# A change to a kernel

A Trainium2 kernel in Tile for eight cores. Each change is traced through the code before it is run; then its result is given, and at the end why.

## The inputs

From the reference program:

~~~python
kernel_name = 'mk_conv_preact_d2_conv_nchw384_25aa02'
def setup_float32(seed: int = 0):
    np.random.seed(seed)
    _w = jnp.asarray
    def _rec_inputs():
        import jax
        import jax.numpy as jnp
        _gk = jax.random.key(0)
        x = -0.0001538 + 1 * jax.random.normal(jax.random.fold_in(_gk, 1), (4, 384, 64, 64), jnp.float32)
        return x
    x = _rec_inputs()
    def _L0_conv_setup():
        import jax, jax.numpy as jnp
        import numpy as np
        DIM = 384
        D_STATE = 16
        D_CONV = 4
        EXPAND = 2
        D_INNER = EXPAND * DIM
        DT_RANK = DIM // 16
        B_SZ, H_SP, W_SP = (4, 64, 64)
        def _silu(v):
            return v * jax.nn.sigmoid(v)
        key = jax.random.key(0)
        ks = jax.random.split(key, 12)
        s = lambda k, shape, scale: jax.random.normal(k, shape, dtype=jnp.float32) * scale
        x = jax.random.normal(ks[0], (B_SZ, DIM, H_SP, W_SP), dtype=jnp.float32)
        inputs = {'x': x, 'ln_w': jnp.ones((DIM,), jnp.float32), 'ln_b': jnp.zeros((DIM,), jnp.float32), 'in_proj_w': s(ks[1], (2 * D_INNER, DIM), DIM ** (-0.5)), 'conv_w': s(ks[2], (D_INNER, 1, D_CONV), D_CONV ** (-0.5)), 'conv_b': s(ks[3], (D_INNER,), 0.02), 'x_proj_w': s(ks[4], (DT_RANK + 2 * D_STATE, D_INNER), D_INNER ** (-0.5)), 'dt_w': s(ks[5], (D_INNER, DT_RANK), DT_RANK ** (-0.5)), 'dt_b': s(ks[6], (D_INNER,), 0.5) - 4.0, 'A_log': jnp.log(jnp.broadcast_to(jnp.arange(1, D_STATE + 1, dtype=jnp.float32), (D_INNER, D_STATE))), 'D': jnp.ones((D_INNER,), jnp.float32), 'out_proj_w': s(ks[7], (DIM, D_INNER), D_INNER ** (-0.5))}
        return inputs
    _L0_conv_all = _L0_conv_setup()
    _L0_conv_in = {k: v for k, v in _L0_conv_all.items() if k in ('ln_w', 'ln_b', 'in_proj_w', 'conv_w', 'conv_b', 'x_proj_w', 'dt_w', 'dt_b', 'A_log', 'D', 'out_proj_w', )}
    del _L0_conv_all
    def _L1_conv_setup():
        import jax, jax.numpy as jnp
        import numpy as np
        K, P, S, HEADS = (3, 1, 2, 12)
        key = jax.random.key(0)
        ks = jax.random.split(key, 6)
        B, C, H, W = (8, 384, 64, 64)
        k4h = K ** 4 * HEADS
        return {'x': jax.random.normal(ks[0], (B, C, H, W), jnp.float32), 'attn_w': jax.random.normal(ks[1], (k4h, C), jnp.float32) * 0.02, 'attn_b': jnp.zeros((k4h,), jnp.float32), 'conv_w': jax.random.normal(ks[2], (K * K * C, C), jnp.float32) * np.sqrt(2.0 / (K * K * C)), 'proj_w': jax.random.normal(ks[3], (C, C), jnp.float32) * 0.02, 'proj_b': jnp.zeros((C,), jnp.float32)}
    _L1_conv_all = _L1_conv_setup()
    _L1_conv_in = {k: v for k, v in _L1_conv_all.items() if k in ('attn_w', 'attn_b', 'conv_w', 'proj_w', 'proj_b', )}
    del _L1_conv_all
    return {
        "x": x,
        "L0_conv_ln_w": _L0_conv_in["ln_w"],
        "L0_conv_ln_b": _L0_conv_in["ln_b"],
        "L0_conv_in_proj_w": _L0_conv_in["in_proj_w"],
        "L0_conv_conv_w": _L0_conv_in["conv_w"],
        "L0_conv_conv_b": _L0_conv_in["conv_b"],
        "L0_conv_x_proj_w": _L0_conv_in["x_proj_w"],
        "L0_conv_dt_w": _L0_conv_in["dt_w"],
        "L0_conv_dt_b": _L0_conv_in["dt_b"],
        "L0_conv_A_log": _L0_conv_in["A_log"],
        "L0_conv_D": _L0_conv_in["D"],
        "L0_conv_out_proj_w": _L0_conv_in["out_proj_w"],
        "L1_conv_attn_w": _L1_conv_in["attn_w"],
        "L1_conv_attn_b": _L1_conv_in["attn_b"],
        "L1_conv_conv_w": _L1_conv_in["conv_w"],
        "L1_conv_proj_w": _L1_conv_in["proj_w"],
        "L1_conv_proj_b": _L1_conv_in["proj_b"],
    }
def setup_inputs():
    return {k: jnp.asarray(v).astype(jnp.bfloat16) for k, v in setup_float32(0).items()}
~~~

## The kernel

This version passes the check below. Parts that the changes do not touch are left out, as marked.

~~~python
import numpy as np
import concourse.bass as bass
from concourse import mybir
from concourse.kernels.custom_comms import collective
BF = mybir.dt.bfloat16
F32 = mybir.dt.float32
ALU = mybir.AluOpType
ACT = mybir.ActivationFunctionType
AX = mybir.AxisListType
ET = mybir.EngineType
T = 512
NCH = 8
NS = 16
HEADS = 12
PAIRS = [[0, 1], [2, 3], [4, 5], [6, 7]]
# ... lines 16 to 27 left out
def kernel(tc, ins, outs):
    nc = tc.nc
    out = outs[0]
    sync = nc.sync
    V, S, G, PE = nc.vector, nc.scalar, nc.gpsimd, nc.tensor
    pid = sync.partition_id()
    hb = pid % 2
    c = np.arange(384)
    gm = (c[:, None] // 12 == c[None, :] // 12).astype(np.float32)
    gmask_d = nc.inline_tensor(gm.reshape(3, 128, 384), name="gmask")
    ident_d = nc.inline_tensor(_bf16(np.eye(128)), name="identc")
    flag = np.zeros((2, 128, 4), np.float32)
    flag[0, :, 0] = 1.0
    flag[1, :, 1] = 1.0
    flag[0, :, 2] = 1.0
    flag[1, :8, 2] = 1.0
    flag_d = nc.inline_tensor(flag, name="flagc")
# ... lines 45 to 50 stand in the diff
    projT_d = nc.dram_tensor("projT_d", [128, 3, 384], BF, kind="Internal")
    im = np.zeros((128, 14), np.float32)
    for i in range(14):
        im[9 * i:9 * i + 9, i] = 1.0
    imask_d = nc.inline_tensor(im, name="imaskc")
    v_d = nc.dram_tensor("v_d", [544, 9, 384], BF, kind="Internal")
    at_d = nc.dram_tensor("at_d", [544, 9, 108], BF, kind="Internal")
    gat_d = [nc.dram_tensor(f"gat{t}_d", [128, 8, 1536], BF, kind="Internal") for t in range(4)]
    X1_d = nc.dram_tensor("x1pad", [384, 68 * 64], BF, kind="Internal")
    with tc.sbuf_pool(name="keep", bufs=1) as keep:
        ident = keep.tile([128, 128], BF, name="ident")
        sync.dma_start(out=ident[:], in_=ident_d[:, :])
        flags = keep.tile([128, 4], F32, name="flags")
        sync.dma_start(out=flags[:], in_=flag_d[bass.ds(hb, 1), :, :].rearrange("a p f -> p (a f)"))
        ones_col = keep.tile([128, 1], BF, name="ones_col")
        V.memset(ones_col[:], 1.0)
# ... lines 67 to 72 left out
        st2 = keep.tile([128, 3, NCH, 6], F32, name="st2")
        def gn_coeffs(pool, psum, mv, tag):
# ... lines 75 to 78 left out
            V.tensor_tensor(sq[:], mv[:, :, 0], mv[:, :, 0], ALU.mult)
            V.tensor_copy(e[:, :, 0], mv[:, :, 0])
            V.tensor_tensor(e[:, :, 1], mv[:, :, 1], sq[:], ALU.add)
            gp = psum.tile([128, 512], F32, name="m")
            for ct in range(3):
                for kt in range(3):
                    PE.matmul(gp[:, 2 * ct:2 * ct + 2], gmask[:, kt, 128 * ct:128 * ct + 128], e[:, kt, :],
                              start=(kt == 0), stop=(kt == 2))
            g = pool.tile([128, 3, 2], F32, name=f"g_{tag}")
            V.tensor_scalar(g[:].rearrange("p a b -> p (a b)"), gp[:, 0:6], 1.0 / 12.0, None, ALU.mult)
            var = pool.tile([128, 3], F32, name=f"var_{tag}")
            V.tensor_tensor(sq[:], g[:, :, 0], g[:, :, 0], ALU.mult)
# ... lines 91 to 93 left out
            S.activation(std[:], var[:], ACT.Sqrt, bias=epsc[:])
            s = pool.tile([128, 3], F32, name=f"s_{tag}")
            V.reciprocal(s[:], std[:])
            b = pool.tile([128, 3], F32, name=f"b_{tag}")
            V.tensor_tensor(b[:], g[:, :, 0], s[:], ALU.mult)
            V.tensor_scalar(b[:], b[:], -1.0, None, ALU.mult)
            return s, b
        with tc.sbuf_pool(name="mw", bufs=1) as mw:
            inT = mw.tile([128, 3, 1152], BF, name="inT")
            wb = mw.tile([128, 9], F32, name="wb")
            xpT = mw.tile([128, 6, 56], BF, name="xpT")
            dtT = mw.tile([24, 384], BF, name="dtT")
            outT = mw.tile([128, 3, 384], BF, name="outT")
            cdiag = mw.tile([128, 6, 4, 128], BF, name="cdiag")
            convb = mw.tile([128, 6], F32, name="convb")
            dtb = mw.tile([128, 3], F32, name="dtb")
            aneg = mw.tile([128, 3, NS], F32, name="aneg")
            ddiag = mw.tile([128, 3, 128], BF, name="ddiag")
# ... lines 112 to 121 stand in the diff
                sync.dma_start(out=lnb[:], in_=ins["L0_conv_ln_b"].rearrange("(t p) -> p t", p=128))
                lnw32 = pw.tile([128, 3], F32, name="lnw32")
                V.tensor_copy(lnw32[:], lnw[:])
                wn = pw.tile([128, 9, 384], BF, name="wn")
                W = ins["L0_conv_in_proj_w"]
                for i, off in enumerate((hb * 384, (1 - hb) * 384, 768 + hb * 384)):
                    sync.dma_start(out=wn[:, 3 * i:3 * i + 3, :],
                                   in_=W[bass.ds(off, 384), :].rearrange("(t p) c -> p t c", p=128))
                xpn = pw.tile([56, 2, 384], BF, name="xpn")
                for i, off in enumerate((hb * 384, (1 - hb) * 384)):
                    sync.dma_start(out=xpn[:, i, :], in_=ins["L0_conv_x_proj_w"][:, bass.ds(off, 384)])
                cwn = pw.tile([128, 6, 4], BF, name="cwn")
                cbn = pw.tile([128, 6], BF, name="cbn")
                for i, off in enumerate((hb * 384, (1 - hb) * 384)):
                    sync.dma_start(out=cwn[:, 3 * i:3 * i + 3, :],
                                   in_=ins["L0_conv_conv_w"][bass.ds(off, 384), 0, :].rearrange("(t p) k -> p t k", p=128))
                    sync.dma_start(out=cbn[:, 3 * i:3 * i + 3],
                                   in_=ins["L0_conv_conv_b"][bass.ds(off, 384)].rearrange("(t p) -> p t", p=128))
                dtn = pw.tile([128, 3, 24], BF, name="dtn")
                sync.dma_start(out=dtn[:], in_=ins["L0_conv_dt_w"].rearrange("(t p) r -> p t r", p=128))
                dtbn = pw.tile([128, 3], BF, name="dtbn")
                sync.dma_start(out=dtbn[:], in_=ins["L0_conv_dt_b"].rearrange("(t p) -> p t", p=128))
                aln = pw.tile([128, 3, NS], BF, name="aln")
                sync.dma_start(out=aln[:], in_=ins["L0_conv_A_log"].rearrange("(t p) n -> p t n", p=128))
                dn = pw.tile([128, 3], BF, name="dn")
                sync.dma_start(out=dn[:], in_=ins["L0_conv_D"].rearrange("(t p) -> p t", p=128))
                on = pw.tile([128, 3, 384], BF, name="on")
                sync.dma_start(out=on[:], in_=ins["L0_conv_out_proj_w"].rearrange("(t p) d -> p t d", p=128))
                g_all = pw.tile([128, 3, 4096], BF, name="g_all")
                for ct in range(3):
                    for q in range(2):
                        sync.dma_start(out=g_all[:, ct, 2048 * q:2048 * q + 2048],
                                       in_=xin[ct, :, 2048 * q:2048 * q + 2048])
                st1 = pw.tile([128, 3, 8, 6], F32, name="st1")
                mv1 = pw.tile([128, 3, 2], F32, name="mv1")
                for ct in range(3):
                    for q in range(8):
                        V.bn_stats(st1[:, ct, q, :], g_all[:, ct, 512 * q:512 * q + 512])
                    V.bn_aggr(mv1[:, ct, :], st1[:, ct, :, :].rearrange("p a b -> p (a b)"))
                s1, b1 = gn_coeffs(pw, pps, mv1, "l0")
                V.tensor_copy(sb1[:, 0:3], s1[:])
                V.tensor_copy(sb1[:, 3:6], b1[:])
                gsq = pw.tile([128, 3, 4096], BF, name="gsq")
                for q in range(4):
                    sl = slice(1024 * q, 1024 * q + 1024)
                    for ct in range(3):
                        V.tensor_scalar(g_all[:, ct, sl], g_all[:, ct, sl], s1[:, ct:ct + 1], b1[:, ct:ct + 1], ALU.mult, ALU.add)
                        if ct == 2:
                            G.tensor_tensor(gsq[:, ct, sl], g_all[:, ct, sl], g_all[:, ct, sl], ALU.mult)
                        else:
                            S.activation(gsq[:, ct, sl], g_all[:, ct, sl], ACT.Square)
                lnp = pps.tile([128, 512], F32, name="m")
                for tb in range(32):
                    sl = slice(128 * tb, 128 * tb + 128)
                    for w, src in ((0, g_all), (1, gsq)):
                        for kt in range(3):
                            PE.matmul(lnp[:, 32 * w + tb:32 * w + tb + 1], src[:, kt, sl], ones_col[:],
                                      start=(kt == 0), stop=(kt == 2))
                mu = pw.tile([128, 64], F32, name="mu")
                V.tensor_scalar(mu[:], lnp[:, 0:64], 1.0 / 384.0, None, ALU.mult)
                mu2 = pw.tile([128, 32], F32, name="mu2")
                V.tensor_tensor(mu2[:], mu[:, 0:32], mu[:, 0:32], ALU.mult)
                V.tensor_tensor(mu2[:], mu[:, 32:64], mu2[:], ALU.subtract)
                V.tensor_scalar(mu2[:], mu2[:], 0.0, None, ALU.max)
                sd = pw.tile([128, 32], F32, name="sd")
                S.activation(sd[:], mu2[:], ACT.Sqrt, bias=epsc[:])
                V.reciprocal(mu2[:], sd[:])
                V.tensor_copy(rstd[:], mu2[:])
                wT = pw.tile([128, 3, 1152], BF, name="wT")
                wS = pw.tile([128, 3, 1152], BF, name="wS")
                for ct in range(3):
                    for a, b in ((0, 5), (5, 9)):
                        tp = pps.tile([128, 1024], BF, name="m")
                        for et in range(a, b):
                            PE.transpose(tp[:, 128 * (et - a):128 * (et - a) + 128], wn[:, et, 128 * ct:128 * ct + 128], ident[:])
                        S.copy(wT[:, ct, 128 * a:128 * b], tp[:, 0:128 * (b - a)])
                    V.tensor_scalar(wS[:, ct, :], wT[:, ct, :], lnw32[:, ct:ct + 1], None, ALU.mult)
                wbp = pps.tile([128, 512], F32, name="m")
                for et in range(9):
                    for ct in range(3):
                        PE.matmul(wbp[:, et:et + 1], wT[:, ct, 128 * et:128 * et + 128], lnb[:, ct:ct + 1],
                                  start=(ct == 0), stop=(ct == 2))
                V.tensor_copy(wb[:], wbp[:, 0:9])
                for e0 in range(0, 1152, 384):
                    cm = pps.tile([128, 512], F32, name="m")
                    for ct in range(3):
                        PE.matmul(cm[:, 0:384], onesm[:], wS[:, ct, e0:e0 + 384], start=(ct == 0), stop=(ct == 2))
                    for ct in range(3):
                        V.scalar_tensor_tensor(inT[:, ct, e0:e0 + 384], cm[:, 0:384], -1.0 / 384.0, wS[:, ct, e0:e0 + 384],
                                               ALU.mult, ALU.add)
                tp = pps.tile([128, 1024], BF, name="m")
                for i in range(6):
                    PE.transpose(tp[:, 64 * i:64 * i + 56], xpn[:, i // 3, 128 * (i % 3):128 * (i % 3) + 128], ident[0:56, 0:56])
                V.tensor_copy(xpT[:], tp[:, 0:384].rearrange("p (a b) -> p a b", b=64)[:, :, 0:56])
                tp = pps.tile([128, 1024], BF, name="m")
                for j in range(3):
                    PE.transpose(tp[0:24, 128 * j:128 * j + 128], dtn[:, j, :], ident[:])
                V.tensor_copy(dtT[:], tp[0:24, 0:384])
                for j in range(3):
                    tp = pps.tile([128, 1024], BF, name="m")
                    for ct in range(3):
                        PE.transpose(tp[:, 128 * ct:128 * ct + 128], on[:, ct, 128 * j:128 * j + 128], ident[:])
                    V.tensor_copy(outT[:, j, :], tp[:, 0:384])
                cw32 = pw.tile([128, 6, 4], F32, name="cw32")
                V.tensor_copy(cw32[:], cwn[:])
                V.tensor_copy(convb[:], cbn[:])
                V.tensor_copy(dtb[:], dtbn[:])
                d32 = pw.tile([128, 3], F32, name="d32")
                V.tensor_copy(d32[:], dn[:])
                for i in range(6):
                    for k in range(4):
                        V.tensor_scalar(cdiag[:, i, k, :], ident[:], cw32[:, i, k:k + 1], None, ALU.mult)
                for j in range(3):
                    V.tensor_scalar(ddiag[:, j, :], ident[:], d32[:, j:j + 1], None, ALU.mult)
                S.activation(aneg[:], aln[:], ACT.Exp)
# ... lines 237 to 448 stand in the diff
            projT = la.tile([128, 3, 384], BF, name="projT")
            attnT = la.tile([128, 3, 972], BF, name="attnT")
            convT = la.tile([128, 3, 9, 384], BF, name="convT")
            xf = la.tile([128, 3, 35, 64], BF, name="xf")
            xn = la.tile([128, 3, 35, 66], BF, name="xn")
            o_all = la.tile([128, 3, 9, 544], BF, name="o_all")
            projb = la.tile([128, 3], BF, name="projb")
            projb32 = la.tile([128, 3], F32, name="projb32")
            ab = la.tile([1, 972], BF, name="abload")
            attnb = la.tile([1, 972], BF, name="attnb")
            pooled = la.tile([128, 3, 17, 32], BF, name="pooled")
            imask = la.tile([128, 14], F32, name="imask")
            G.memset(xn[:], 0.0)
            S.dma_start(out=attnT[:], in_=attnT_d[:, :, :])
            for k in range(9):
                (sync, S)[k % 2].dma_start(out=convT[:, :, k, :], in_=convT_d[k])
            S.dma_start(out=projT[:], in_=projT_d[:, :, :])
            S.dma_start(out=ab[:], in_=ins["L1_conv_attn_b"].rearrange("(o f) -> o f", o=1))
            S.dma_start(out=projb[:], in_=ins["L1_conv_proj_b"].rearrange("(t p) -> p t", p=128))
            S.dma_start(out=imask[:], in_=imask_d[:, :])
# ... lines 469 to 471 left out
            for ct in range(3):
                V.bn_aggr(mv2[:, ct, :], st2[:, ct, :, :].rearrange("p a b -> p (a b)"))
            sync.dma_start(out=xf[:].rearrange("p t r w -> p t (r w)"),
                           in_=X1_d.rearrange("(t p) f -> p t f", p=128)[:, :, bass.ds(hb * 2048, 35 * 64)])
            with tc.psum_pool(name="lps0", bufs=2) as lps0:
                s2, b2 = gn_coeffs(la, lps0, mv2, "l1")
            for r0, r1 in ((0, 9), (9, 35)):
                for ct in range(3):
                    V.tensor_scalar(xn[:, ct, r0:r1, 1:65], xf[:, ct, r0:r1, :], s2[:, ct:ct + 1], b2[:, ct:ct + 1],
                                    ALU.mult, ALU.add)
                if r0 == 0:
                    V.tensor_scalar(xn[:, :, 0, :], xn[:, :, 0, :], flags[:, 1:2], None, ALU.mult)
                a0, a1 = (0, 4) if r0 == 0 else (4, 17)
                for ct in range(3):
                    t1 = lwk.tile([128, 13, 64], BF, name="t1")
                    V.tensor_tensor(t1[:, 0:a1 - a0, :], xn[:, ct, 1 + 2 * a0:1 + 2 * a1:2, 1:65],
                                    xn[:, ct, 2 + 2 * a0:2 + 2 * a1 - 1:2, 1:65], ALU.add)
                    V.tensor_tensor(pooled[:, ct, a0:a1, :], t1[:, 0:a1 - a0, 0:64:2], t1[:, 0:a1 - a0, 1:64:2], ALU.add)
            pf = pooled[:].rearrange("p t r w -> p t (r w)")
            with (
                tc.psum_pool(name="psl", bufs=1) as psl,
                tc.psum_pool(name="psv", bufs=2) as psv,
                tc.psum_pool(name="pso", bufs=2) as pso,
                tc.psum_pool(name="psq", bufs=2) as psq,
                tc.collective(replica_groups=[list(range(8))], shared_outs=[g_[:, :, :] for g_ in gat_d], sems=4) as cc,
            ):
                scale = float(32 ** -0.5)
                def vconv(tl):
                    r0, nr = 4 * tl, (4 if tl < 4 else 1)
                    m = 32 * nr
                    vt = lwk.tile([128, 9, 384], BF, name="vt")
                    for q in range(9):
                        ki, kj = q // 3, q % 3
                        p = psv.tile([128, 512], F32, name="v")
                        for ct in range(3):
                            for r in range(nr):
                                PE.matmul(p[32 * r:32 * r + 32, 0:384], xn[:, ct, 2 * (r0 + r) + ki, kj:kj + 63:2],
                                          convT[:, ct, q, :], start=(ct == 0), stop=(ct == 2),
                                          tile_position=(0, 32 * r), skip_group_check=True)
# ... lines 511 to 538 left out
                    at = lwk.tile([128, 9, 108], BF, name="at")
# ... lines 540 to 555 left out
                def mix(tl, vg, ag):
# ... lines 557 to 563 left out
                    for gg in range(ng):
# ... lines 565 to 572 left out
                        src = op[:, :, 0:9 * np_].rearrange("c t (i p) -> c t p i", p=9)
                        S.copy(o_all[:, :, :, g0:g0 + np_], src)
                def project(rb):
                    fin = lwk.tile([128, 3, 512], BF, name="fin")
                    m0 = 4 * rb
                    for ot in range(3):
                        p = psq.tile([128, 8, 64], F32, name="q")
                        mms = []
                        for ki in (1, 2, 0):
                            for kj in (1, 2, 0):
                                for ct in range(3):
# ... lines 584 to 586 left out
                                    if kj == 1:
                                        dst = p[:, ra:8:2, 0:64:2]
                                    elif kj == 2:
                                        dst = p[:, ra:8:2, 1:64:2]
                                    else:
                                        rhs = rhs[:, :, 1:32]
                                        dst = p[:, ra:8:2, 1:62:2]
# ... lines 594 to 599 left out
                    return cc.remote_dma_broadcast_einops(
                        gat_d[rb].rearrange("p r f -> p r f"), fin[:].rearrange("p t f -> p (t f)"),
                        remote_sem=cc.sems[rb], repeat="R p f -> S p R f")
                def store(rb, inc):
                    cc.wait_inc(cc.sems[rb], inc, acquire=[gat_d[rb][:, :, :]])
                    for b in range(4):
                        for hh in range(2):
                            r0 = 32 * hh + 8 * rb
# ... lines 608 to 614 left out
                for tl in range(5):
# ... lines 616 to 618 left out
                    nxt = regroup(tl + 1) if tl < 4 else None
# ... lines 620 to 626 left out
~~~

## The check

Each version is built for the chip and then run in the instruction-level simulator with its race detector on. The run must end, and the outputs must be finite and agree with the reference within bounds. A version can fail by a data race, a semaphore race, a deadlock, NaN or inf, wrong values, a read of memory that it has not written, or a refusal by the build. The simulator fills memory that was never written with NaN and refuses most reads of bytes that still belong to an earlier tile. Tile gives a tile its slot at its first write; tiles of one tag take their slots in the order in which the code first writes them, while other ready work may be reordered; a deadlock over slots is found when the kernel is built.

## Change 1, to the kernel above

~~~diff
--- before.py
+++ after.py
@@ -45,6 +45,7 @@
     xin = ins["x"][0].rearrange("(t p) h w -> t p (h w)", p=128)
     P_d = [nc.dram_tensor(f"part{k}", [384, T], BF, kind="Internal") for k in range(NCH)]
     R_d = [nc.dram_tensor(f"red{k}", [384, T], BF, kind="Internal") for k in range(NCH)]
+    D_d = [nc.dram_tensor(f"bdiag{h}", [128, 4, 128, 8], BF, kind="Internal") for h in range(2)]
     C_d = [nc.dram_tensor(f"cst{k}", [NS, T], BF, kind="Internal") for k in range(NCH)]
     attnT_d = nc.dram_tensor("attnT_d", [128, 3, 972], BF, kind="Internal")
     convT_d = nc.dram_tensor("convT_d", [9, 128, 3, 384], BF, kind="Internal")
@@ -112,10 +113,12 @@
             fident = mw.tile([128, 128], BF, name="fident")
             sb1 = mw.tile([128, 6], F32, name="sb1")
             rstd = mw.tile([128, 32], BF, name="rstd")
-            maskI = mw.tile([128, 128, 4], BF, name="maskI")
-            V.tensor_copy(maskI[:], ident[:].unsqueeze(2).to_broadcast([128, 128, 4]))
             V.tensor_scalar(fident[:], ident[:], flags[:, 0:1], None, ALU.mult)
             with tc.sbuf_pool(name="pw", bufs=1) as pw, tc.psum_pool(name="pps", bufs=4) as pps:
+                zd = pw.tile([128, 4096], BF, name="zd")
+                G.memset(zd[:], 0.0)
+                for h in range(2):
+                    nc.gpsimd.dma_start(out=D_d[h].rearrange("p a b n -> p (a b n)"), in_=zd[:])
                 lnw = pw.tile([128, 3], BF, name="lnw")
                 sync.dma_start(out=lnw[:], in_=ins["L0_conv_ln_w"].rearrange("(t p) -> p t", p=128))
                 lnb = pw.tile([128, 3], BF, name="lnb")
@@ -237,212 +240,272 @@
                 V.tensor_scalar(aneg[:], aneg[:], -1.0, None, ALU.mult)
             with (
                 tc.sbuf_pool(name="ma", bufs=2) as ma,
-                tc.sbuf_pool(name="ms", bufs=3) as ms,
+                tc.sbuf_pool(name="ms", bufs=1) as ms,
                 tc.psum_pool(name="psb", bufs=3) as psb,
                 tc.psum_pool(name="psy", bufs=1) as psy,
                 tc.psum_pool(name="psm", bufs=2) as psm,
             ):
-                state = {}
+                LA = 11
+                SL = 3 * NS
+                state = [dict() for _ in range(NCH)]
                 hs = [[mw.tile([128, T], BF, name=f"h{j}_{n}") for n in range(NS)] for j in range(3)]
-                xbprev = {}
-                def l1_weights():
+                xbt = mw.tile([128, 6, T + 4], BF, name="xbt")
+                V.memset(xbt[:], 0.0)
+                later = []
+                def weight_pieces():
                     aw = ins["L1_conv_attn_w"].rearrange("(hp q) c -> q hp c", q=9)
                     for q in range(9):
-                        t = ma.tile([128, 384], BF, name="wload")
-                        sync.dma_start(out=t[0:108, :], in_=aw[q])
-                        tp = psm.tile([128, 1024], BF, name="m")
-                        for ct in range(3):
-                            PE.transpose(tp[:, 128 * ct:128 * ct + 108], t[0:108, 128 * ct:128 * ct + 128], ident[0:108, 0:108])
-                        w = ma.tile([128, 3, 128], BF, name="wst")
-                        S.mul(w[:, :, 0:108], tp[:, 0:384].rearrange("p (a b) -> p a b", b=128)[:, :, 0:108], 0.25)
-                        sync.dma_start(out=attnT_d[:, :, 108 * q:108 * q + 108], in_=w[:, :, 0:108])
-                        yield
+                        yield aw[q], 108, attnT_d[:, :, 108 * q:108 * q + 108], 0.25
                     for k in range(9):
                         for ot in range(3):
-                            t = ma.tile([128, 384], BF, name="wload")
                             r0 = 384 * k + 128 * ot
-                            sync.dma_start(out=t[:], in_=ins["L1_conv_conv_w"][r0:r0 + 128, :])
-                            tp = psm.tile([128, 1024], BF, name="m")
-                            for ct in range(3):
-                                PE.transpose(tp[:, 128 * ct:128 * ct + 128], t[:, 128 * ct:128 * ct + 128], ident[:])
-                            w = ma.tile([128, 3, 128], BF, name="wst")
-                            S.copy(w[:].rearrange("p a b -> p (a b)"), tp[:, 0:384])
-                            sync.dma_start(out=convT_d[k, :, :, 128 * ot:128 * ot + 128], in_=w[:])
-                            yield
+                            yield ins["L1_conv_conv_w"][r0:r0 + 128, :], 128, convT_d[k, :, :, 128 * ot:128 * ot + 128], 1.0
                     for ot in range(3):
-                        t = ma.tile([128, 384], BF, name="wload")
-                        sync.dma_start(out=t[:], in_=ins["L1_conv_proj_w"][128 * ot:128 * ot + 128, :])
-                        tp = psm.tile([128, 1024], BF, name="m")
-                        for ct in range(3):
-                            PE.transpose(tp[:, 128 * ct:128 * ct + 128], t[:, 128 * ct:128 * ct + 128], ident[:])
+                        yield (ins["L1_conv_proj_w"][128 * ot:128 * ot + 128, :], 128,
+                               projT_d[:, :, 128 * ot:128 * ot + 128], 1.0)
+                pieces = weight_pieces()
+                def weight_piece():
+                    nxt = next(pieces, None)
+                    if nxt is None:
+                        return
+                    src, rows, dst, scale = nxt
+                    t = ma.tile([128, 384], BF, name="wload")
+                    sync.dma_start(out=t[0:rows, :], in_=src)
+                    tp = psm.tile([128, 1024], BF, name="m")
+                    for ct in range(3):
+                        PE.transpose(tp[:, 128 * ct:128 * ct + rows], t[0:rows, 128 * ct:128 * ct + 128], ident[0:rows, 0:rows])
+                    def evac():
                         w = ma.tile([128, 3, 128], BF, name="wst")
-                        S.copy(w[:].rearrange("p a b -> p (a b)"), tp[:, 0:384])
-                        sync.dma_start(out=projT_d[:, :, 128 * ot:128 * ot + 128], in_=w[:])
-                        yield
-                def phase_a(k):
-                    t0 = T * k
-                    d = {}
-                    state[k] = d
-                    rp = psm.tile([128, 512], F32, name="m")
-                    for tb in range(4):
-                        col = 4 * k + tb
-                        PE.matmul(rp[:, 128 * tb:128 * tb + 128], rstd[:, col:col + 1].to_broadcast([128, 128]), ident[:],
-                                  start=True, stop=True)
-                    rb = ma.tile([128, T], BF, name="rb")
-                    S.copy(rb[:], rp[:])
-                    xo = ma.tile([128, 3, T], BF, name="xo")
-                    sync.dma_start(out=xo[:], in_=xin[:, :, t0:t0 + T].rearrange("t p f -> p t f"))
-                    d["xo"] = xo
-                    xr = ma.tile([128, 3, T], BF, name="xr", bufs=1)
-                    for ct in range(3):
-                        V.tensor_scalar(xr[:, ct, :], xo[:, ct, :], sb1[:, ct:ct + 1], sb1[:, 3 + ct:4 + ct], ALU.mult, ALU.add)
-                    V.tensor_tensor(xr[:], xr[:], rb[:].unsqueeze(1).to_broadcast([128, 3, T]), ALU.mult)
-                    yield
-                    xb = []
-                    for i in range(6):
+                        S.mul(w[:, :, 0:rows], tp[:, 0:384].rearrange("p (a b) -> p a b", b=128)[:, :, 0:rows], scale)
+                        sync.dma_start(out=dst, in_=w[:, :, 0:rows])
+                    later.append(evac)
+                def feed(kc):
+                    d = state[kc]
+                    t0 = T * kc
+                    items = []
+                    def load():
+                        d["xo"] = ma.tile([128, 3, T], BF, name="xo")
+                        sync.dma_start(out=d["xo"][:], in_=xin[:, :, t0:t0 + T].rearrange("t p f -> p t f"))
+                        d["xr"] = ma.tile([128, 3, T], BF, name="xr", bufs=1)
+                        rp = psm.tile([128, 512], F32, name="m")
+                        for tb in range(4):
+                            col = 4 * kc + tb
+                            PE.matmul(rp[:, 128 * tb:128 * tb + 128], rstd[:, col:col + 1].to_broadcast([128, 128]), ident[:],
+                                      start=True, stop=True)
+                        def evac():
+                            d["rb"] = ma.tile([128, T], BF, name="rb", bufs=1)
+                            S.copy(d["rb"][:], rp[:])
+                        later.append(evac)
+                    items.append((0, load))
+                    def norm(ct):
+                        V.tensor_scalar(d["xr"][:, ct, :], d["xo"][:, ct, :], sb1[:, ct:ct + 1], sb1[:, 3 + ct:4 + ct], ALU.mult, ALU.add)
+                        V.tensor_tensor(d["xr"][:, ct, :], d["xr"][:, ct, :], d["rb"][:], ALU.mult)
+                    for ct in range(3):
+                        items.append((3 + ct, lambda ct=ct: norm(ct)))
+                    def tail():
+                        V.tensor_copy(xbt[:, :, 1:4], xbt[:, :, T + 1:T + 4])
+                    items.append((6, tail))
+                    def inp(i):
                         p = psm.tile([128, 512], F32, name="m")
                         for ct in range(3):
-                            PE.matmul(p[:], inT[:, ct, 128 * i:128 * i + 128], xr[:, ct, :], start=(ct == 0), stop=(ct == 2))
-                        xt = ma.tile([128, T], BF, name=f"xb{i}")
-                        S.activation(xt[:], p[:], ACT.Identity, bias=wb[:, i:i + 1])
-                        xb.append(xt)
-                        if i % 2:
-                            yield
-                    xc = []
+                            PE.matmul(p[:], inT[:, ct, 128 * i:128 * i + 128], d["xr"][:, ct, :], start=(ct == 0), stop=(ct == 2))
+                        return p
+                    def inproj(i):
+                        p = inp(i)
+                        later.append(lambda: S.activation(xbt[:, i, 4:T + 4], p[:], ACT.Identity, bias=wb[:, i:i + 1]))
                     for i in range(6):
+                        items.append((7 + i, lambda i=i: inproj(i)))
+                    d["xc"] = [None] * 6
+                    def conv(i):
                         p = psm.tile([128, 512], F32, name="m")
-                        prev = xbprev.get(i)
-                        mms = []
-                        for kk in (3, 2, 1, 0):
-                            s = 3 - kk
-                            mms.append((p[:, s:T], cdiag[:, i, kk, :], xb[i][:, 0:T - s]))
-                            if s and prev is not None:
-                                mms.append((p[:, 0:s], cdiag[:, i, kk, :], prev[:, T - s:T]))
-                        for n_, (o_, l_, r_) in enumerate(mms):
-                            PE.matmul(o_, l_, r_, start=(n_ == 0), stop=(n_ == len(mms) - 1), skip_group_check=True)
-                        xct = ma.tile([128, T], BF, name=f"xc{i}", bufs=2 if i < 3 else 1)
-                        S.activation(xct[:], p[:], ACT.Silu, bias=convb[:, i:i + 1])
-                        xc.append(xct)
+                        for kk in range(4):
+                            PE.matmul(p[:], cdiag[:, i, kk, :], xbt[:, i, 1 + kk:1 + kk + T], start=(kk == 0), stop=(kk == 3))
+                        def evac():
+                            d["xc"][i] = ma.tile([128, T], BF, name=f"xc{i}", bufs=2 if i < 3 else 1)
+                            S.activation(d["xc"][i][:], p[:], ACT.Silu, bias=convb[:, i:i + 1])
+                        later.append(evac)
                     for i in range(6):
-                        xbprev[i] = xb[i]
-                    d["xc"] = xc
-                    d["sz"] = []
+                        items.append((14 + i, lambda i=i: conv(i)))
+                    d["sz"] = [None] * 3
+                    def gate(j):
+                        p = inp(6 + j)
+                        def evac():
+                            d["sz"][j] = ma.tile([128, T], BF, name=f"sz{j}")
+                            S.activation(d["sz"][j][:], p[:], ACT.Silu, bias=wb[:, 6 + j:7 + j])
+                        later.append(evac)
                     for j in range(3):
+                        items.append((20 + j, lambda j=j: gate(j)))
+                    def xproj():
                         p = psm.tile([128, 512], F32, name="m")
-                        for ct in range(3):
-                            PE.matmul(p[:], inT[:, ct, 768 + 128 * j:896 + 128 * j], xr[:, ct, :], start=(ct == 0), stop=(ct == 2))
-                        zt = ma.tile([128, T], BF, name=f"sz{j}")
-                        S.activation(zt[:], p[:], ACT.Silu, bias=wb[:, 6 + j:7 + j])
-                        d["sz"].append(zt)
-                    yield
-                    p = psm.tile([128, 512], F32, name="m")
-                    for i in range(6):
-                        PE.matmul(p[0:56, :], xpT[:, i, :], xc[i][:], start=(i == 0), stop=(i == 5))
-                    xd = ma.tile([56, T], BF, name="xd")
-                    S.copy(xd[:], p[0:56, :])
-                    sync.dma_start(out=C_d[k][:, :], in_=xd[40:56, :])
-                    d["cb"] = []
-                    for h in range(4):
-                        cb = ma.tile([128, 4, T], BF, name="cb", bufs=6)
-                        sync.dma_start(out=cb[:], in_=C_d[k][4 * h:4 * h + 4, :].unsqueeze(0).to_broadcast([128, 4, T]))
-                        d["cb"].append(cb)
-                    bp = psm.tile([128, 1024], BF, name="m")
-                    for tb in range(4):
-                        PE.transpose(bp[:, 64 * tb:64 * tb + 56], xd[:, 128 * tb:128 * tb + 128], ident[0:56, 0:56])
-                    bt = ma.tile([128, 4, NS], BF, name="bt")
-                    V.tensor_copy(bt[:], bp[:, 0:256].rearrange("p (a b) -> p a b", b=64)[:, :, 24:40])
-                    d["D"] = []
-                    for h in range(4):
-                        row = []
+                        for i in range(6):
+                            PE.matmul(p[0:56, :], xpT[:, i, :], d["xc"][i][:], start=(i == 0), stop=(i == 5))
+                        def evac():
+                            xd = ma.tile([56, T], BF, name="xd")
+                            d["xd"] = xd
+                            S.copy(xd[:], p[0:56, :])
+                            sync.dma_start(out=C_d[kc][:, :], in_=xd[40:56, :])
+                        later.append(evac)
+                    items.append((23, xproj))
+                    def btrans():
+                        bp = psm.tile([128, 1024], BF, name="m")
                         for tb in range(4):
-                            dg = ma.tile([128, 128, 4], BF, name=f"dg{tb}", bufs=6)
-                            V.tensor_tensor(dg[:], maskI[:], bt[:, tb, 4 * h:4 * h + 4].unsqueeze(1).to_broadcast([128, 128, 4]), ALU.mult)
-                            row.append(dg)
-                        d["D"].append(row)
-                    yield
-                    d["dt"] = []
-                    us = []
+                            PE.transpose(bp[:, 64 * tb:64 * tb + 56], d["xd"][:, 128 * tb:128 * tb + 128], ident[0:56, 0:56])
+                        def evac():
+                            bt = ma.tile([128, 4, NS], BF, name="bt")
+                            S.copy(bt[:], bp[:, 0:256].rearrange("p (a b) -> p a b", b=64)[:, :, 24:40])
+                            d["cb"], d["D"] = [], []
+                            for h in range(2):
+                                v = D_d[h][:, :, :, :]
+                                diag = bass.AP(tensor=v.tensor, offset=0, ap=[[4104, 128], [1024, 4], [1, 8]])
+                                sync.dma_start(out=diag, in_=bt[:, :, 8 * h:8 * h + 8])
+                                D = ma.tile([128, 4, 128, 8], BF, name="D", bufs=3)
+                                sync.dma_start(out=D[:], in_=v)
+                                d["D"].append(D)
+                                for c2 in (2 * h, 2 * h + 1):
+                                    cb = ma.tile([128, 4, T], BF, name="cb", bufs=5)
+                                    sync.dma_start(out=cb[:], in_=C_d[kc][4 * c2:4 * c2 + 4, :].unsqueeze(0).to_broadcast([128, 4, T]))
+                                    d["cb"].append(cb)
+                        later.append(evac)
+                    items.append((25, btrans))
+                    d["dt"] = [None] * 3
+                    d["u"] = [None] * 3
+                    def delta(j):
+                        p = psm.tile([128, 512], F32, name="m")
+                        PE.matmul(p[:], dtT[:, 128 * j:128 * j + 128], d["xd"][0:24, :], start=True, stop=True)
+                        def evac():
+                            dtt = ma.tile([128, T], BF, name=f"dt{j}")
+                            S.activation(dtt[:], p[:], ACT.Softplus, bias=dtb[:, j:j + 1])
+                            d["dt"][j] = dtt
+                            d["u"][j] = ma.tile([128, T], BF, name=f"u{j}", bufs=1)
+                            G.tensor_tensor(d["u"][j][:], dtt[:], d["xc"][j][:], ALU.mult)
+                        later.append(evac)
                     for j in range(3):
-                        p = psm.tile([128, 512], F32, name="m")
-                        PE.matmul(p[:], dtT[:, 128 * j:128 * j + 128], xd[0:24, :], start=True, stop=True)
-                        dtt = ma.tile([128, T], BF, name=f"dt{j}")
-                        S.activation(dtt[:], p[:], ACT.Softplus, bias=dtb[:, j:j + 1])
-                        d["dt"].append(dtt)
-                        u = ma.tile([128, T], BF, name=f"u{j}", bufs=1)
-                        V.tensor_tensor(u[:], dtt[:], xc[j][:], ALU.mult)
-                        us.append(u)
-                    yield
-                    uT = ma.tile([128, 4, 384], BF, name="uT")
-                    for tb in range(0, 4, 2):
+                        items.append((30 + j // 2, lambda j=j: delta(j)))
+                    def utrans(tb):
+                        if tb == 0:
+                            d["uT"] = ma.tile([128, 4, 384], BF, name="uT")
                         tp = psm.tile([128, 1024], BF, name="m")
                         for a in range(2):
                             for j in range(3):
                                 PE.transpose(tp[:, 384 * a + 128 * j:384 * a + 128 * j + 128],
-                                             us[j][:, 128 * (tb + a):128 * (tb + a) + 128], ident[:])
-                        S.copy(uT[:, tb:tb + 2, :].rearrange("p a b -> p (a b)"), tp[:, 0:768])
-                    d["uT"] = uT
-                    yield
-                def scans(k):
+                                             d["u"][j][:, 128 * (tb + a):128 * (tb + a) + 128], ident[:])
+                        later.append(lambda: S.copy(d["uT"][:, tb:tb + 2, :].rearrange("p a b -> p (a b)"), tp[:, 0:768]))
+                    items.append((37, lambda: utrans(0)))
+                    items.append((38, lambda: utrans(2)))
+                    if kc >= 1:
+                        for s in (27, 34, 40, 42, 44, 46):
+                            items.append((s, weight_piece))
+                    return items
+                def finish(k):
                     d = state[k]
-                    yg, yps = [], []
+                    d["yg"] = [None] * 3
+                    items = []
+                    def gated(j):
+                        d["yg"][j] = ms.tile([128, T], BF, name=f"yg{j}")
+                        V.tensor_tensor(d["yg"][j][:], d["y"][j][:], d["sz"][j][:], ALU.mult)
                     for j in range(3):
-                        yp = psy.tile([128, 512], F32, name=f"y{j}")
-                        PE.matmul(yp[:], ddiag[:, j, :], d["xc"][j][:], start=True, stop=False)
-                        yps.append(yp)
-                    for n in range(NS):
-                        for j in range(3):
-                            a = ms.tile([128, T], F32, name="a", bufs=6)
-                            S.activation(a[:], d["dt"][j][:], ACT.Exp, scale=aneg[:, j, n:n + 1])
-                            bp = psb.tile([128, 512], F32, name="b")
-                            for tb in range(4):
-                                PE.matmul(bp[:, 128 * tb:128 * tb + 128], d["uT"][:, tb, 128 * j:128 * j + 128],
-                                          d["D"][n // 4][tb][:, :, n % 4], start=True, stop=True)
-                            h = hs[j][n]
-                            V.tensor_tensor_scan(h[:], a[:], bp[:], 0.0 if k == 0 else h[:, T - 1:T], ALU.mult, ALU.add)
-                            hc = ms.tile([128, T], BF, name="hc", bufs=4)
-                            G.tensor_tensor(hc[:], h[:], d["cb"][n // 4][:, n % 4, :], ALU.mult)
-                            PE.matmul(yps[j][:], ident[:], hc[:], start=False, stop=(n == NS - 1))
-                            yield
-                    for j in range(3):
-                        g = ms.tile([128, T], BF, name=f"yg{j}", bufs=1)
-                        V.tensor_tensor(g[:], yps[j][:], d["sz"][j][:], ALU.mult)
-                        yg.append(g)
-                    xo = d["xo"]
-                    po = ms.tile([128, 3, T], BF, name="po", bufs=1)
-                    for ct in range(3):
+                        items.append((j, lambda j=j: gated(j)))
+                    def outproj(ct):
+                        if ct == 0:
+                            d["po"] = ms.tile([128, 3, T], BF, name="po")
                         p = psm.tile([128, 512], F32, name="m")
                         for j in range(3):
-                            PE.matmul(p[:], outT[:, j, 128 * ct:128 * ct + 128], yg[j][:], start=(j == 0), stop=False)
-                        PE.matmul(p[:], fident[:], xo[:, ct, :], start=False, stop=True)
-                        S.copy(po[:, ct, :], p[:])
-                    sync.dma_start(out=P_d[k].rearrange("(t p) f -> p t f", p=128), in_=po[:])
-                    collective(tc, "AllReduce", ALU.add, PAIRS, [P_d[k][:, :]], [R_d[k][:, :]])
-                    xs = ms.tile([128, 3, T], BF, name="xs", bufs=1)
-                    sync.dma_start(out=xs[:], in_=R_d[k].rearrange("(t p) f -> p t f", p=128))
-                    for ct in range(3):
-                        V.bn_stats(st2[:, ct, k, :], xs[:, ct, :])
-                    sync.dma_start(out=X1_d[:, 64 + T * k:64 + T * k + T], in_=R_d[k][:, :])
-                    yield
+                            PE.matmul(p[:], outT[:, j, 128 * ct:128 * ct + 128], d["yg"][j][:], start=(j == 0), stop=False)
+                        PE.matmul(p[:], fident[:], d["xo"][:, ct, :], start=False, stop=True)
+                        later.append(lambda: S.copy(d["po"][:, ct, :], p[:]))
+                    for ct in range(3):
+                        items.append((4 + ct, lambda ct=ct: outproj(ct)))
+                    def exchange():
+                        sync.dma_start(out=P_d[k].rearrange("(t p) f -> p t f", p=128), in_=d["po"][:])
+                        collective(tc, "AllReduce", ALU.add, PAIRS, [P_d[k][:, :]], [R_d[k][:, :]])
+                        d["xs"] = ms.tile([128, 3, T], BF, name="xs")
+                        sync.dma_start(out=d["xs"][:], in_=R_d[k].rearrange("(t p) f -> p t f", p=128))
+                        sync.dma_start(out=X1_d[:, 64 + T * k:64 + T * k + T], in_=R_d[k][:, :])
+                    items.append((8, exchange))
+                    def stats(ct):
+                        V.bn_stats(st2[:, ct, k, :], d["xs"][:, ct, :])
+                    for ct in range(3):
+                        items.append((45 + ct, lambda ct=ct: stats(ct)))
+                    return items
+                NG = SL * NCH
+                at_, bt_, hct = {}, {}, {}
+                def loc(g):
+                    s = g % SL
+                    return state[g // SL], g // SL, s // 3, s % 3
+                def emit_exp(g):
+                    d, k, n, j = loc(g)
+                    a = ms.tile([128, T], F32, name="a", bufs=LA + 2)
+                    S.activation(a[:], d["dt"][j][:], ACT.Exp, scale=aneg[:, j, n:n + 1])
+                    at_[g] = a
+                def emit_b(g):
+                    if g >= NG:
+                        return
+                    d, k, n, j = loc(g)
+                    bp = psb.tile([128, 512], F32, name="b")
+                    for tb in range(4):
+                        PE.matmul(bp[:, 128 * tb:128 * tb + 128], d["uT"][:, tb, 128 * j:128 * j + 128],
+                                  d["D"][n // 8][:, tb, :, n % 8], start=True, stop=True)
+                    bt_[g] = bp
+                def emit_scan(g):
+                    d, k, n, j = loc(g)
+                    h = hs[j][n]
+                    V.tensor_tensor_scan(h[:], at_.pop(g)[:], bt_.pop(g)[:], 0.0 if k == 0 else h[:, T - 1:T], ALU.mult, ALU.add)
+                    hc = ms.tile([128, T], BF, name="hc", bufs=4)
+                    G.tensor_tensor(hc[:], h[:], d["cb"][n // 4][:, n % 4, :], ALU.mult)
+                    hct[g] = hc
+                def emit_y(g):
+                    if g < 0:
+                        return
+                    d, k, n, j = loc(g)
+                    if n == 0:
+                        d.setdefault("y", [None] * 3)[j] = psy.tile([128, 512], F32, name=f"y{j}")
+                        PE.matmul(d["y"][j][:], ddiag[:, j, :], d["xc"][j][:], start=True, stop=False)
+                    PE.matmul(d["y"][j][:], ident[:], hct.pop(g)[:], start=False, stop=(n == NS - 1))
+                def flush():
+                    todo = list(later)
+                    later.clear()
+                    for f in todo:
+                        f()
                 zt = keep.tile([128, 3, 192], BF, name="zt")
                 V.memset(zt[:], 0.0)
                 x1v = X1_d.rearrange("(t p) f -> p t f", p=128)
                 sync.dma_start(out=x1v[:, :, 0:64], in_=zt[:, :, 0:64])
                 sync.dma_start(out=x1v[:, :, 65 * 64:68 * 64], in_=zt[:])
-                with tc.manual_schedule(engines={ET.Activation}):
-                    for _ in phase_a(0):
-                        pass
-                    lw = l1_weights()
+                with tc.manual_schedule(engines={ET.Activation, ET.PE, ET.DVE}):
+                    for s, f in feed(0):
+                        f()
+                        flush()
+                    exp_next = 0
+                    while exp_next < LA:
+                        emit_exp(exp_next)
+                        exp_next += 1
+                    emit_b(0)
+                    emit_b(1)
+                    quiet = set(range(15, 24)) | {31, 32}
                     for k in range(NCH):
-                        pa = phase_a(k + 1) if k + 1 < NCH else iter(())
-                        for i, _ in enumerate(scans(k)):
-                            if i % 4 == 3 and i >= 3:
-                                next(pa, None)
-                            if i % 8 == 5 and k >= 1:
-                                next(lw, None)
-                        for _ in pa:
-                            pass
-                    for _ in lw:
-                        pass
+                        items = (finish(k - 1) if k else []) + (feed(k + 1) if k + 1 < NCH else [])
+                        for s in range(SL):
+                            g = SL * k + s
+                            want = min(g + LA, NG - 1)
+                            if s in quiet and k + 1 < NCH:
+                                want = min(want, g)
+                            for _ in range(2):
+                                if exp_next <= want:
+                                    emit_exp(exp_next)
+                                    exp_next += 1
+                            flush()
+                            emit_b(g + 2)
+                            emit_scan(g)
+                            emit_y(g - 2)
+                            for s_, f in items:
+                                if s_ == s:
+                                    f()
+                    emit_y(NG - 2)
+                    emit_y(NG - 1)
+                    flush()
+                    for _, f in sorted(finish(NCH - 1), key=lambda it: it[0]):
+                        f()
+                        flush()
         with (
             tc.sbuf_pool(name="la", bufs=1) as la, tc.sbuf_pool(name="lw", bufs=2) as lwk,
         ):
~~~

### Trace

1. Hunks in order.
 - Hunk 1 adds DRAM tensors `D_d[h]`, `[128, 4, 128, 8]` BF.
 - Hunk 2 drops `maskI`, adds `zd` in `pw`, and zeroes both `D_d` through the gpsimd queue.
 - Hunk 3 rewrites the main phase. `ms` has default bufs 1. `xbt` replaces the `xb` tiles. `D` (bufs 3) is read back from DRAM and `cb` has bufs 5. Evacuations move into `later`, and `feed`/`finish` yield items keyed by slot 0..47. `manual_schedule` now covers Activation, PE and DVE.

2. `D_d` layout. `ap=[[4104, 128], [1024, 4], [1, 8]]` at offset 0 gives element p·4096 + p·8 + tb·1024 + n, which is `[p, tb, p, n]`. That is the diagonal, with `bt[:, :, 8h:8h+8]` as source of shape `[128, 4, 8]`. `emit_b` reads `[:, tb, :, n % 8]`, a 128×128 diagonal of B. Off-diagonal zeros come from `zd`, written by `G.memset` before the DMA. The values close. Whether the hand-built AP is ordered against the full-view read `in_=v` depends on dependency tracking over the same `v.tensor`; the printed lines give one tensor and nothing more.

3. `xbt` values. Inputs go to columns 4..T+3, and tap kk reads from 1+kk, so tap 3 reads the current sample. `tail` copies T+1..T+3 to 1..3 at slot 6, before `inproj` (from slot 7) overwrites. Chunk 0 copies zeros from `V.memset(xbt[:], 0.0)`. Correct.

4. PSUM. `psb` 3 + `psy` 3 + `psm` 2 = 8 banks. Does `psm` with two slots jam? Slot 30 issues `delta(0)` and `delta(1)`, and slot 31's `flush()` runs before `delta(2)`. All other slots issue at most one `psm` tile: slots 4..6 have `outproj` beside DVE-only items, while 0 has `load` beside `gated(0)`. Closed by `flush()` at each slot's start.

5. `a` tiles: 13 slots, at most g..g+11 live, and exp g+11 takes the slot of a(g−2), scanned earlier. Slots 15..23 and 31, 32 emit none; catch-up at two per slot reaches 47 by slot 36. The next chunk's first exp comes at slot 37, after the `dt` evacuations at 31 and 32. `hc`: hc(g) needs y(g−4), emitted at slot g−2. `psy`: `gated(0)` at slot 0 precedes the new `y0` at slot 2, and j = 1, 2 shift by one. These hold.

6. `uT` evacuates at slots 38 and 39, and `emit_b` for the next chunk first runs at slot 46. `D` number 2k+3 takes the slot of 2k, whose last `emit_b` is at slot 21, before slot 26. `cb` (k+1, 3) takes the slot of cb(k, 2), whose readers run at slots 24..35 while the DMA is written into the code at slot 26. Its load sits on `sync`, which is not in the manual set, and nothing in manual order needs it before slot 36 of chunk k+1. It merely waits.

7. Space, in bytes per partition.
 - `mw`: 17,824 for the weights + 352 small + 49,152 (`hs`) + 6,192 (`xbt`) = 73,520.
 - `ma`: xo 6,144, xr 3,072, rb 1,024, xc 9,216, sz 6,144, xd 2,048, bt 256, cb 20,480, D 24,576, dt 6,144, u 3,072, uT 6,144, wload 1,536, wst 1,536 = 91,392.
 - `ms`: a 26,624, hc 4,096, yg, po and xs 3,072 each = 39,936.
 - Sum 204,848. The printed part of `keep` (zt 1,152, st2 576, ident 256 and small) is about 2,000.
 That is near 206,900 against about 208 KiB (224 − 16 KiB, as the Trainium skill's SBUF page counts). It fits narrowly, with left-out tiles uncertain.

8. Operand legality. `V.tensor_tensor_scan` takes one SBUF and one PSUM tensor input. The Trainium skill's PSUM page allows at most one PSUM tensor input per VectorE instruction, and `gated` also has one. `G.tensor_tensor` for `u` and `hc` reads SBUF only. All matmul outputs are fp32, with BF only for transposes. Legal.

9. `xo`. `d["xo"] = ma.tile([128, 3, T], BF, name="xo")` inherits bufs 2. Chunk 0's tile is xo0 and `feed(1)` at k = 0 takes xo1. At k = 1, `feed(2)` loads xo2 at slot 0. Which tile must be freed first? It is xo0, and its last reader is `PE.matmul(p[:], fident[:], d["xo"][:, ct, :], ...)` in `finish(0)`, placed by `items.append((4 + ct, ...outproj...))` at slots 4, 5 and 6 of k = 1.

10. Who waits for xo2? `items.append((3 + ct, ...norm...))` puts `norm(0)` on DVE at slot 3, after scan(3) in that slot (chunk-local numbers). It reads xo2. In DVE's fixed order scan(4) at slot 4 follows it. So scan(4) cannot run until xo2 is loaded, which needs `outproj(2)` on PE at slot 6.

11. Can PE reach slot 6 without scan(4)? PE order from slot 3:
 - slot 3: b(5), which needs scan(2); y(1).
 - slot 4: b(6), which takes the bank of b(3), freed by scan(3), done; y(2); `outproj(0)`.
 - slot 5: b(7), which takes the bank of b(4), since `psb` has 3 slots. b(4) is read by scan(4), which has not run.
 PE stops at b(7), before `outproj(1)` and `outproj(2)`. The third `psb` slot gives no slack here.

12. The cycle: `norm(0)` on DVE ← xo2 load ← release of xo0 ← `outproj(1)`, `outproj(2)` on PE ← b(7) ← scan(4) on DVE ← `norm(0)`. Could reordering break it? DVE and PE are both in `engines={ET.Activation, ET.PE, ET.DVE}`, so they keep code order, and the `sync` DMA has no free `xo` slot to move to. At k = 0 there is no `finish` and xo1 is free, so the fault first arises at k = 1.

13. `exchange` at slot 8 and `stats` at 45..47 use single `po` and `xs`. The next `po` write at slot 5 of the following chunk comes after the exchange DMA, and `xs` is read by 47 and reloaded at slot 8. No further cycle.

14. Weighing. The `xo` cycle does not depend on timing, only on manual order and two slots, so the scheduler should find no ready instruction and report it at build. The narrow space sum (step 7) and the `D_d` ordering (step 2) are only possible faults. The forecast is a deadlock over the `xo` slots; the remaining doubt is whether manual order is as strict as the name says.

Verdict before the run: it deadlocks (chance of passing: 8 in 100).

### Result

The version deadlocked.

~~~text
concourse.bass_interp.DeadlockException: Deadlock detected!
Tile xo_1671 (needed by I-1672, InstDMACopy from kernel.py::288) is waiting for a slot of tag 'xo' (without tag= or offset=, a tile's tag is its name) of pool 'ma' (bufs=2); all of that tag's slots are held by xo_694, xo_909.
Tile wload_2365 (needed by I-2366, InstDMACopy from kernel.py::273) is waiting for a slot of tag 'wload' (without tag= or offset=, a tile's tag is its name) of pool 'ma' (bufs=2); all of that tag's slots are held by wload_2159, wload_2269.
Tile b_1748 (needed by I-1749, InstMatmult from kernel.py::446) is waiting for a slot of tag 'b' (without tag= or offset=, a tile's tag is its name) of pool 'psb' (bufs=3); all of that tag's slots are held by b_1696, b_1711, b_1726.
Tile a_1764 (needed by I-1765, InstActivation from kernel.py::438) is waiting for a slot of tag 'a' (without tag= or offset=, a tile's tag is its name) of pool 'ms' (bufs=13); all of that tag's slots are held by a_1551, a_1565, a_1582, a_1596, a_1613, a_1627, a_1644, a_1658, a_1679, a_1694, a_1709, a_1724, a_1745.
If the tiles on a line above must be live at the same time, raise bufs= for their tag or give some of them another tag.
Core 0, ins I-1722, InstTensorScalarPtr from kernel.py::301 deadlocked waiting for instruction I-1672, InstDMACopy from kernel.py::288 to complete in instruction I-1722
Core 0, ins I-1723, InstTensorTensor from kernel.py::302 deadlocked waiting for instruction I-1722, InstTensorScalarPtr from kernel.py::301 to complete in instruction I-1723
Core 0, ins I-1731, InstTensorScalarPtr from kernel.py::452 deadlocked waiting for instruction I-1723, InstTensorTensor from kernel.py::302 to start in instruction I-1731
Core 0, ins I-1733, InstTensorTensor from kernel.py::454 deadlocked waiting for instruction I-1731, InstTensorScalarPtr from kernel.py::452 to complete in instruction I-1733
[cut]
~~~

## Trying a fix

Steps 9 to 12 found this fault: xo_1671 is the third `xo` tile, xo_694 and xo_909 hold both slots, and I-1722 is `norm(0)`; b_1748 is the blocked b(7). The repair must place `norm` after slot 6, where `outproj(2)` last reads the old tile.

~~~diff
--- before.py
+++ after.py
@@ -302,5 +302,5 @@
                         V.tensor_tensor(d["xr"][:, ct, :], d["xr"][:, ct, :], d["rb"][:], ALU.mult)
                     for ct in range(3):
-                        items.append((3 + ct, lambda ct=ct: norm(ct)))
+                        items.append((7, lambda ct=ct: norm(ct)))
                     def tail():
                         V.tensor_copy(xbt[:, :, 1:4], xbt[:, :, T + 1:T + 4])
@@ -315,5 +315,5 @@
                         later.append(lambda: S.activation(xbt[:, i, 4:T + 4], p[:], ACT.Identity, bias=wb[:, i:i + 1]))
                     for i in range(6):
-                        items.append((7 + i, lambda i=i: inproj(i)))
+                        items.append((8 + i, lambda i=i: inproj(i)))
                     d["xc"] = [None] * 6
                     def conv(i):
~~~

All three outprojs now precede `norm` without needing any later scan: b(8), at slot 6, needs only scan(5). `inproj` runs at 8 to 13, still before its `conv` at 14 to 19, with one `psm` tile per slot. No space is added. What remains are faults the deadlock may have hidden: the ordering of the diagonal writes to `D_d`, wrong values, or a later wait through `cb`. Chance of passing: 77 in 100.

The patched version passed the check.

The run confirms that with `norm` at slot 7 and `inproj` at 8 to 13 the build finds no deadlock and the check passes; the patched version was not run on a chip. This cures the fault. It gives up the spread of `norm` over slots 3 to 5. "must place `norm` after slot 6" is too strong: a third `xo` slot would also break the cycle, for 3,072 bytes more per partition. By step 7's estimate it would fit. The `inproj` shift was not tested alone.

## Why change 1 failed

The rule is in the message: a tag has only its own slots, and a new tile waits until an old one is released. `load` gives `xo` no count of its own, so it inherits `bufs=2`.

Before the change, `scans(k)` wrote its output projections into the code before `phase_a(k + 2)` asked for the next `xo`, and only Activation was in manual order. The change loads at slot 0, ahead of `outproj`, and fixes the order on PE and DVE as well.

On a chip. The build stops while the instructions are being ordered, so no program exists and nothing reaches a chip.

The trace in hindsight. The forecast was right. Steps 9 to 12 decided it, and they hold. The rest of the cycle is in the message; that the later `outproj` calls stand behind b(7) on PE follows from the code. Step 5's "at most g..g+11 live" is one short in the stuck state: the exp of slot 5 had taken its slot while scan 4 still held a(4), so a(4) to a(16) fill the 13 `a` slots. Step 7 rested on left-out lines. The patched version changes no tile's size or count and builds, so the fit is settled, though not the exact total. Step 2 left the `D_d` ordering open; the patched version keeps those lines, and its clean run reports no race there in the simulator. Step 14's doubt about manual order is settled too.

To carry over. When a change fixes the order of several engines by hand, take each rotating tile whose last reader comes, in code order, after the load of the tile that takes its slot. Check that no engine must pass the new tile's first use before that last reader can be reached, counting the PSUM slots in between.
